# A change to a kernel

A Trainium2 kernel in raw Bass. Each change is traced through the code before it is run; then its result is given, and at the end why.

## The inputs

From the reference program:

~~~python
kernel_name = 'mk_seq_postln_d1_jaxref_r8_5413f3'
~~~

The reference program's inputs, by name, type and shape:

~~~text
L0_attn_x: float32 [4, 1024, 256]
L0_attn_Wq: float32 [256, 2048]
L0_attn_bq: float32 [2048]
L0_attn_Wk: float32 [256, 2048]
L0_attn_bk: float32 [2048]
L0_attn_Wv: float32 [256, 2048]
L0_attn_bv: float32 [2048]
L0_attn_Wo: float32 [2048, 256]
L0_attn_bo: float32 [256]
L0_ffn_w_gate: int8 [256, 1024]
L0_ffn_w_up: int8 [256, 1024]
L0_ffn_w_down: int8 [1024, 256]
L0_ffn_s_gate: float32 [1024]
L0_ffn_s_up: float32 [1024]
L0_ffn_s_down: float32 [256]
~~~

## The kernel

This version passes the check below. Parts that the changes do not touch are left out, as marked.

~~~python
import numpy as np
import concourse.bass as bass
from concourse import mybir
F32, F32R, BF16, I8 = mybir.dt.float32, mybir.dt.float32r, mybir.dt.bfloat16, mybir.dt.int8
ACT, ALU, AX = mybir.ActivationFunctionType, mybir.AluOpType, mybir.AxisListType
B, N, DIM = 4, 1024, 256
H, D = 16, 128
P = 128
KT = DIM // P
NT = N // P
GQ = 512
TPG = GQ // P
HEADS = B * H
PAIRS = HEADS // 2
INTER = 1024
JT = INTER // P
FG = B * N // GQ
SCALE = D ** -0.5
EPS = 1e-5
MASKED = -1e38
WQKV = 3 * KT * P
def layer(nc, x_rows, x_cols, w_heads, bias_qk, bias_v, wo_heads, bias_o, wg8, wu8, wd8, s_gate, s_up,
          s_down, rope_cos, rope_sin, ident_in, mask_in, out):
    def sb(name, shape, dt=F32):
        return nc.alloc_sbuf_tensor(name, shape, dt)
    def pb(name, cols):
        return nc.alloc_psum_tensor(name, [P, cols], F32)
    def sem(name):
        return nc.alloc_semaphore(name)
    recip_d = nc.dram_tensor("recip_d", (2, GQ), F32).ap()
    attn_d = nc.dram_tensor("attn_d", (B, P, NT, DIM), F32).ap()
    xT = sb("xT", [P, 2, KT, N], F32R)
    x_raw = sb("x_raw", [P, KT, N])
# ... lines 34 to 36 left out
    W = [sb(f"W{s}", [P, 2, 2, KT, P], F32R) for s in "AB"]
    WV = sb("WV", [P, 2, KT, 2, P], F32R)
    WO = sb("WO", [P, 2, 2, DIM], F32R)
    QK = [sb(f"QK{s}", [P, 2, 2, N], F32R) for s in "AB"]
    V = [sb(f"V{s}", [P, 2, NT, 2 * P], F32R) for s in "AB"]
    OT = [sb(f"OT{s}", [P, 2, N], F32R) for s in "AB"]
    prob_at = [[P * sum(TPG * g + z + 1 for z in range(i)) for i in range(TPG + 1)] for g in range(2)]
    prob = [sb(f"prob{g}", [P, prob_at[g][TPG]]) for g in range(2)]
    PT = sb("PT", [P, 2, 2, GQ], F32R)
    resid = sb("resid", [P, 2 * NT, DIM])
    cos_t = sb("cos_t", [P, N])
    sin_t = sb("sin_t", [P, N])
    proj = sb("proj", [P, 2, GQ])
    swap = sb("swap", [P, 2, GQ])
    rot = sb("rot", [P, 4, GQ])
    norm_o = sb("norm_o", [P, 2, GQ])
    recip_b = sb("recip_b", [P, 2, GQ])
    ident = sb("ident", [P, P])
    mask_row = sb("mask_row", [P, N], BF16)
    zeros = sb("zeros", [P, GQ], BF16)
    bqk = sb("bqk", [P, 2, H])
    bias_m = sb("bias_m", [P, 2, 2])
    bias_o_m = sb("bias_o_m", [P, 2])
    bv_t = sb("bv_t", [P, H])
    neg_max = sb("neg_max", [P, NT])
    row_sum = sb("row_sum", [P, NT])
    recip = sb("recip", [P, 2, TPG])
    w8, w32 = (x_raw[:, :, :].rearrange("p t n -> p (t n)")[:, 0:3 * KT * INTER // 4].bitcast(t)
               .rearrange("p (w n) -> p w n", w=3) for t in (I8, mybir.dt.int32))
    sg_t = sb("sg_t", [P, 2, JT])
    bo_b = sb("bo_b", [P, DIM])
    sd_b = sb("sd_b", [P, DIM])
    stats = sb("stats", [P, 2, TPG, 6])
    mv = sb("mv", [P, 2, TPG, 2])
    var_eps = sb("var_eps", [P, 2, TPG])
    rstd = sb("rstd", [P, 2, TPG])
    minus_half = sb("minus_half", [P, TPG])
    S = [pb("S0", N), pb("S1", N)]
    TP = [pb("TP0", GQ), pb("TP1", GQ)]
    O = pb("O", GQ)
    PJ = pb("PJ", GQ)
    v_psum = PJ[:, :].rearrange("p (t c) -> p t c", t=2)
    consts_in, resid_in, consts_ready = (sem(n) for n in ("consts_in", "resid_in", "consts_ready"))
    W_in, x_first, x_in = sem("W_in"), sem("x_first"), sem("x_in")
    WV_in, wv_hi, wv_lo = sem("WV_in"), sem("wv_hi"), sem("wv_lo")
    attn_out, attn_in, late_in = sem("attn_out"), sem("attn_in"), sem("late_in")
    WO_in = sem("WO_in")
    w_hi, w_lo, WO_hi, WO_lo = (sem(n) for n in ("w_hi", "w_lo", "WO_hi", "WO_lo"))
    x_hi, x_lo = sem("x_hi"), sem("x_lo")
    scored, transposed, attended, chunked, v_made, wo_made = (
        sem(n) for n in ("scored", "transposed", "attended", "chunked", "v_made", "wo_made"))
    exped, pt_hi, chunk_sb, rot_hi, v_hi, o_hi = (
        sem(n) for n in ("exped", "pt_hi", "chunk_sb", "rot_hi", "v_hi", "o_hi"))
    maxed, pt_lo, cos_done, rot_done, v_lo, o_norm, recip_ok, added = (
        sem(n) for n in ("maxed", "pt_lo", "cos_done", "rot_done", "v_lo", "o_norm", "recip_ok", "added"))
    bias_at, bias_o_at, o_biased = sem("bias_at"), sem("bias_o_at"), sem("o_biased")
    sin_done, rot_lo, o_lo = (sem(n) for n in ("sin_done", "rot_lo", "o_lo"))
    swapped = [sem("swapped0"), sem("swapped1")]
    recip_out = sem("recip_out")
    recip_in = [sem("recip_in0"), sem("recip_in1")]
    def n_scored(n, s):
        return 8 * n + (s + 1)
    def score_view(a, s):
        if s == TPG:
            return a.rearrange("p (b c) -> p b c", b=2)[:, :, 0:(s + 1) * P // 2]
        return a[:, 0:(s + 1) * P]
    def row_view(a, s):
        return a.rearrange("p (b c) -> p b c", b=2) if s == TPG else a
    def n_step(n, k):
        return 12 * n + (k + 1 - 8)
    def n_four(m, c):
        return 4 * m + (c + 1)
    def n_w(m, q):
        return 2 * m + (q + 1)
    def n_pair(n, par):
        return n + 2 if par == 0 else n + 1
    def n_v(n, par, i):
        return 2 * n_pair(n, par) + (i + 1)
    def n_v_all(head, par):
        return 2 * head + (4 if par == 0 else 2)
    def makes_v(n):
        return not (isinstance(n, int) and n >= HEADS - 2)
    def v_group(n, par, s):
        if isinstance(n, int) and n < 0:
            return s - 4 if s >= 4 else None
        return {5: 2 * par, 7: 2 * par + 1}.get(s) if makes_v(n) else None
    def n_x(b, half):
        return b * 2 + (half + 1)
    def qk_part(w):
        return w[:, 0:2 * KT * P].rearrange("p (q t c) -> p q t c", q=2, t=KT)
    def v_part(w):
        return w[:, :, 2 * KT * P:].rearrange("h p (t c) -> p h t c", t=KT)
    def by_head(part):
        return WV[:, part, :, :, :].rearrange("p t h c -> p h t c")
    def half_resid(b):
        return resid[:, bass.ds((b & 1) * NT, NT), :]
    def halves(a, part, half):
        return (a if part is None else a[:, part])[:, :, half * GQ:(half + 1) * GQ]
    def n_group(n, g):
        return 2 * n + (g + 1)
    def n_made(n, i):
        return 2 * (n - 2) + (i + 1)
    def n_added(n, i):
        return 2 * (n - 2) + (4 + i + 1)
    def wait(e, s, value):
        if not (isinstance(value, int) and value <= 0):
            e.wait_ge(s, value)
    def n_has(n, project):
        return project and not (isinstance(n, int) and n + 2 >= HEADS)
    def w_piece(n, s):
        return s - (4 if isinstance(n, int) and n < 0 else 2)
    def output_of(n, par, s, out_proj):
        if not out_proj:
            return None
        if par == 0:
            slots = {2: 0, 3: 1, 6: 2, 7: 3} if isinstance(n, int) and n == HEADS else {2: 0, 3: 1}
        else:
            slots = {1: 2, 2: 3}
        return (n - par, slots[s]) if s in slots else None
    def output_bank(s):
        return S[(s + 1) % 2][:, GQ:]
    def step(k):
        g, j = (1, k) if k < 8 else (0, k - 8)
        return g, j, max(0, j - TPG * g) * P
    def sequence_timelines(e, run):
        def four(first, next_x=None):
            run(first, 0, 0, True, True, True, True)
            run(first + 1, 1, 0, True, True, True, True)
            run(first + 2, 0, 1, True, True, True, True, next_x)
            run(first + 3, 1, 1, True, True, True, True, next_x)
        run(-1, 1, 1, False, False, True, False)
        run(0, 0, 0, True, False, True, False)
        run(1, 1, 0, True, True, True, False)
        run(2, 0, 1, True, True, True, True)
        run(3, 1, 1, True, True, True, True)
        with e.Fori(1, H // 4 - 1) as it:
            four(it * 4)
        with e.Fori(0, B - 1) as b:
            four(b * H + (H - 4), b + 1)
            with e.Fori(1, H // 4) as it:
                four(b * H + it * 4 + (H - 4))
        run(HEADS - 4, 0, 0, True, True, True, True)
        run(HEADS - 3, 1, 0, True, True, True, True)
        run(HEADS - 2, 0, 1, True, True, True, True)
        run(HEADS - 1, 1, 1, True, True, False, True)
        run(HEADS, 0, 0, False, True, False, True)
    free_v = [V[0][:, a, :, :].rearrange("p t d -> p (t d)") for a in range(2)]
    ffn_w = [xT[:, a, :, :].rearrange("p t n -> p (t n)") for a in range(2)] + [free_v[0]]
    x1T = [t.rearrange("p (a t q) -> p a t q", a=2, t=KT)
           for t in (free_v[1], OT[0][:, :, :].rearrange("p a n -> p (a n)"))]
    fuse = [q[:, :, :, :].rearrange("p a b n -> p (a b n)").rearrange("p (a j q) -> p a j q", a=2, q=GQ)
            for q in QK]
    fuse_f, silu = proj, swap
    down_s = norm_o[:, :, :].rearrange("p b (t c) -> p b t c", c=DIM)
    down_psum = [x[:, :].rearrange("p (t c) -> p t c", c=DIM) for x in (O, PJ)]
    x1 = rot[:, :, 0:DIM]
    w8_in, w_ready, half_in, x1_in = (sem(n) for n in ("w8_in", "w_ready", "half_in", "x1_in"))
    summed, measured, averaged, eps_in, powed = (
        [sem(f"{n}{w}") for w in (1, 2)] for n in ("summed", "measured", "averaged", "eps_in", "powed"))
    x1_done, y_done, out_done = (sem(n) for n in ("x1_done", "y_done", "out_done"))
    normalised = (x1_done, y_done)
    xt_up, xt_hi, xt_lo, gate_up, silued, fused, fuse_hi, fuse_lo, downed, down_read = (
        sem(n) for n in ("xt_up", "xt_hi", "xt_lo", "gate_up", "silued", "fused", "fuse_hi", "fuse_lo", "downed",
                         "down_read"))
    DOWN_AFTER = {0: [-2], 1: [-1], 2: [], 3: [0, 1], 4: [2], 5: [3], 6: [4], 7: [5]}
    late_rows = [p[:, 0:tiles * DIM].rearrange("p (t c) -> p t c", c=DIM) for p, tiles in ((prob[1], 12), (prob[0], 4))]
    def rows(g, t, count=1):
        if g < 2:
            held = resid[:, g * TPG + t:g * TPG + t + count, :]
        elif g < 5:
            held = late_rows[0][:, (g - 2) * TPG + t:(g - 2) * TPG + t + count, :]
        elif g == 5:
            held = late_rows[1][:, t:t + count, :]
        else:
            held = resid[:, (g - 4) * TPG + t:(g - 4) * TPG + t + count, :]
        return held.rearrange("p a c -> p (a c)")
    def groups(run):
        for g in range(FG):
            run(g, g % 2, g == 0, g < FG - 1)
    with nc.Block() as block:
        @block.sync
        def _(sp):
            for half, loaded in ((0, x_first), (1, x_in)):
                sp.dma_start(halves(x_raw, None, half), x_cols[0][:, :, half * GQ:(half + 1) * GQ].rearrange(
                    "t p n -> p t n")).then_inc(loaded, 16)
            for dst, src in ((bqk[:, :, :], bias_qk), (cos_t[:, :], rope_cos), (sin_t[:, :], rope_sin),
# ... lines 223 to 225 left out
                             (sd_b[:, :], s_down.to_broadcast([P, DIM]))):
                sp.dma_start(dst, src).then_inc(consts_in, 16)
            def run(n, par, vb, own, prev, project, out_proj, next_x=None):
                for s in range(8):
                    if project and s < 4:
                        m, c = n + 1, s
                        sp.wait_ge(chunk_sb, n_four(m, c))
                        for lo, hi in ((0, D // 2), (D // 2, 0)):
                            sp.dma_start(swap[lo:lo + D // 2, c % 2, :],
                                         proj[hi:hi + D // 2, c % 2, :]).then_inc(swapped[c % 2], 16)
                    if isinstance(n, int) and n == 0 and s == 6:
                        for b in range(2):
                            sp.dma_start(resid[:, b * NT:(b + 1) * NT, :], x_rows[b]).then_inc(resid_in, 16)
                    if isinstance(n, int) and n == HEADS - 2 and s == 0:
                        sp.wait_ge(x_lo, n_x(B - 1, 1))
                        for i, src in enumerate((wg8, wu8, wd8)):
                            sp.dma_start(w32[:, i, :], src).then_inc(w8_in, 16)
                    if prev and s in (1, 2):
                        reciprocals(n - 1, 1, s == 1)
                    if own and s in (4, 5):
                        reciprocals(n, 0, s == 4)
                    if s == 0 and par == 0 and next_x is not None:
                        sp.wait_ge(x_lo, n_x(next_x - 1, 1))
                        sp.dma_start(x_raw[:, :, :], x_cols[bass.ds(next_x, 1)].rearrange("b t p n -> p (b t) n")
                                     ).then_inc(x_in, 16)
            def reciprocals(n, g, out_part):
                if out_part:
                    sp.wait_ge(recip_ok, n_group(n, g))
                    sp.dma_start(recip_d[g].rearrange("(p t) -> p t", p=P), recip[:, g, :]
                                 ).then_inc(recip_out, 16)
                else:
                    sp.wait_ge(recip_out, 16 * n_group(n, g))
                    sp.dma_start(recip_b[:, g, :], recip_d[g:g + 1, :].to_broadcast([P, GQ])
                                 ).then_inc(recip_in[g], 16)
            sequence_timelines(sp, run)
            sp.wait_ge(transposed, n_step(HEADS, 7))
            sp.dma_start(late_rows[0][:, 0:NT, :], attn_d[1]).then_inc(late_in, 16)
            sp.dma_start(late_rows[0][:, NT:NT + TPG, :], attn_d[2][:, 0:TPG, :]).then_inc(late_in, 16)
            sp.dma_start(late_rows[1], attn_d[2][:, TPG:NT, :]).then_inc(late_in, 16)
            out_v = out.rearrange("(g t p) c -> g p t c", t=TPG, p=P)
            for g in range(FG):
                sp.wait_ge(y_done, 4 * g + 4)
                sp.dma_start(out_v[g], rows(g, 0, TPG).rearrange("p (t c) -> p t c", c=DIM)).then_inc(out_done, 16)
            sp.wait_ge(out_done, 16 * FG)
        @block.gpsimd
        def _(pool):
            def run(n, par, vb, own, prev, project, out_proj, next_x=None):
                m = n + 1
                for s in range(8):
                    if isinstance(n, int) and n == HEADS - 1 and s == 2:
                        inverse_root(0, 0)
                    if prev and par == 0 and s == 0:
                        pool.wait_ge(WO_hi, n >> 1)
                        nc.gpsimd.tensor_tensor(WO[:, :, 1, :], wo_raw[:, :, :], WO[:, :, 0, :].bitcast(F32),
                                                ALU.subtract).then_inc(WO_lo, 1)
                    if prev and s in (1, 7):
                        g = s // 4
                        q, o = (1 - par) , slice(g * GQ, (g + 1) * GQ)
                        pool.wait_ge(o_hi, n_group(n - 1, g))
                        nc.gpsimd.tensor_tensor(norm_o[:, g, :], norm_o[:, g, :],
                                                bias_o_m[:, q:q + 1].to_broadcast([P, GQ]),
                                                ALU.add).then_inc(o_biased, 1)
                        pool.wait_ge(o_biased, n_group(n - 1, g))
                        nc.gpsimd.tensor_tensor(OT[q][:, 1, o], norm_o[:, g, :], OT[q][:, 0, o].bitcast(F32),
                                                ALU.subtract).then_inc(o_lo, 1)
                    if project and 1 <= s < 5:
                        c = s - 1
                        pool.wait_ge(swapped[c % 2], 32 * (2 * m + (c // 2 + 1)))
                        half = slice((c // 2) * GQ, (c // 2 + 1) * GQ)
                        nc.gpsimd.tensor_tensor(swap[:, c % 2, :], swap[:, c % 2, :], sin_t[:, half],
                                                ALU.mult).then_inc(sin_done, 1)
                        pool.wait_ge(sin_done, n_four(m, c))
                        pool.wait_ge(cos_done, n_four(m, c))
                        nc.gpsimd.tensor_tensor(rot[:, c, :], rot[:, c, :], swap[:, c % 2, :],
                                                ALU.add).then_inc(rot_done, 1)
                    if next_x is not None and par == 0 and s in (2, 5):
                        half = s // 4
                        pool.wait_ge(x_hi, n_x(next_x, half))
                        nc.gpsimd.tensor_tensor(halves(xT, 1, half), halves(x_raw, None, half),
                                                halves(xT, 0, half).bitcast(F32), ALU.subtract).then_inc(x_lo, 1)
                    if project and 3 <= s < 7:
                        c = s - 3
                        pool.wait_ge(rot_hi, n_four(m, c))
                        half = slice((c // 2) * GQ, (c // 2 + 1) * GQ)
                        q = QK[1 - par]
                        nc.gpsimd.tensor_tensor(q[:, c % 2, 1, half], rot[:, c, :],
                                                q[:, c % 2, 0, half].bitcast(F32),
                                                ALU.subtract).then_inc(rot_lo, 1)
                    if n_has(n, project) and w_piece(n, s) in range(2):
                        w_low(n + 2, par, w_piece(n, s))
                    if par == 0 and s == 1 and own and makes_v(n):
                        pool.wait_ge(wv_hi, (n >> 1) + 2)
                        nc.gpsimd.tensor_tensor(by_head(1), wv_raw[:, :, :, :], by_head(0).bitcast(F32),
                                                ALU.subtract).then_inc(wv_lo, 1)
            def w_low(m, buf, q):
                pool.wait_ge(w_hi, n_w(m, q))
                nc.gpsimd.tensor_tensor(W[buf][:, q, 1, :, :], w_raw[:, q, :, :],
                                        W[buf][:, q, 0, :, :].bitcast(F32), ALU.subtract).then_inc(w_lo, 1)
# ... lines 324 to 329 left out
            def inverse_root(w, g):
                pool.wait_ge(eps_in[w], g + 1)
                wait(pool, normalised[w], TPG * g)
                nc.gpsimd.tensor_tensor(rstd[:, w, :], var_eps[:, w, :], minus_half[:, :], ALU.pow
                                        ).then_inc(powed[w], 1)
            sequence_timelines(pool, run)
            def group(g, par, first, more):
                for j in range(JT):
                    pool.wait_ge(fuse_hi, 8 * g + (j + 1))
                    nc.gpsimd.tensor_tensor(fuse[j % 2][:, 1, j // 2, :], fuse_f[:, j % 2, :],
                                            fuse[j % 2][:, 0, j // 2, :].bitcast(F32),
                                            ALU.subtract).then_inc(fuse_lo, 1)
                    if more and j == 1:
                        inverse_root(0, g + 1)
                    if not first and j == 4:
                        inverse_root(1, g - 1)
            groups(group)
            inverse_root(1, FG - 1)
        @block.scalar
        def _(act):
            copy = lambda o, i: nc.scalar.activation(o, i, ACT.Copy)
            act.dma_start(w_raw[:, :, :, :], qk_part(w_heads[0])).then_inc(W_in, 16)
            act.dma_start(wv_raw[:, :, :, :], v_part(w_heads[0:2])).then_inc(WV_in, 16)
            def x_high(b, half):
                if isinstance(b, int) and half == 0:
                    act.wait_ge(x_first, 16)
                else:
                    act.wait_ge(x_in, b * 16 + 16)
                copy(halves(xT, 0, half), halves(x_raw, None, half)).then_inc(x_hi, 1)
            def w_high(m, buf, q):
                act.wait_ge(W_in, 16 * (m + 1))
                copy(W[buf][:, q, 0, :, :].rearrange("p t c -> p (t c)"),
                     w_raw[:, q, :, :].rearrange("p t c -> p (t c)")).then_inc(w_hi, 1)
            def head_column(m):
                return slice(m % H, m % H + 1) if isinstance(m, int) else bass.ds(m & (H - 1), 1)
            def projection_bias(m, buf):
                nc.scalar.copy(bias_m[:, buf, :], bqk[:, :, head_column(m)].rearrange("p b h -> p (b h)")
                               ).then_inc(bias_at, 1)
            def load_w(m):
                act.wait_ge(w_lo, n_w(m - 1, 1))
                src = w_heads[m % H] if isinstance(m, int) else \
                    w_heads[bass.ds(m & (H - 1), 1), :, :].rearrange("b p n -> (b p) n")
                act.dma_start(w_raw[:, :, :, :], qk_part(src)).then_inc(W_in, 16)
            def wv_high(pair):
                act.wait_ge(WV_in, 16 * (pair + 1))
                wait(act, v_made, 4 * pair)
                copy(by_head(0), wv_raw[:, :, :, :]).then_inc(wv_hi, 1)
            def load_wv(n):
                act.wait_ge(wv_lo, (n >> 1) + 2)
                src = w_heads[(n + 4) % H:(n + 4) % H + 2] if isinstance(n, int) else \
                    w_heads.rearrange("(a h) p n -> a h p n", h=2)[bass.ds(((n >> 1) + 2) & (H // 2 - 1), 1)
                                                                   ].rearrange("a h p n -> (a h) p n")
                act.dma_start(wv_raw[:, :, :, :], v_part(src)).then_inc(WV_in, 16)
# ... lines 383 to 388 left out
            load_wv(-2)
            act.wait_ge(consts_ready, 1)
            projection_bias(0, 0)
            def run(n, par, vb, own, prev, project, out_proj, next_x=None):
                m, nxt = n + 1, 1 - par
                for s in range(8):
                    if s < 4:
                        if own:
                            softmax(n, s)
                        if project:
                            chunk_out(m, nxt, s)
                        if isinstance(n, int) and n == HEADS - 1:
                            ffn_weights(s)
                        if prev:
# ... lines 403 to 412 left out
                    if i is not None:
# ... lines 414 to 416 left out
                        copy(V[1 - vb][:, 0, 2 * i:2 * i + 2, :], v_psum).then_inc(v_hi, 1)
                    if isinstance(n, int) and n == HEADS and s == 4:
                        for t in range(TPG):
                            fixed_x1(0, t)
                    if prev and s in (0, 4):
                        g = s // 4
                        o = slice(g * GQ, (g + 1) * GQ)
                        act.wait_ge(o_norm, n_group(n - 1, g))
                        act.wait_ge(bias_o_at, n)
                        if not isinstance(n, int) or n > 2:
                            act.wait_ge(added, n_added(n, -1) if par == 0 else n_added(n - 1, 2 * g + 1))
                        nc.scalar.activation(OT[nxt][:, 0, o], norm_o[:, g, :], ACT.Identity,
                                             bias=bias_o_m[:, nxt:nxt + 1]).then_inc(o_hi, 1)
                    if isinstance(n, int) and n == HEADS and s == 5:
                        for t in range(KT):
                            x1T_high(0, 0, t)
                    if project and 3 <= s < 7:
                        c = s - 3
                        half = slice((c // 2) * GQ, (c // 2 + 1) * GQ)
                        act.wait_ge(rot_done, n_four(m, c))
                        copy(QK[nxt][:, c % 2, 0, half], rot[:, c, :]).then_inc(rot_hi, 1)
                    if n_has(n, project) and w_piece(n, s) in range(2):
                        w_high(n + 2, par, w_piece(n, s))
                    if par == 0 and s == 1 and own and makes_v(n):
                        wv_high((n >> 1) + 1)
                    if par == 0 and s == 5 and own and makes_v(n) and n_has(n + 2 if isinstance(n, int) else n, True):
                        load_wv(n)
                    if s == 5 and n_has(n, project):
                        projection_bias(n + 2, par)
                    if s == 5 and own:
                        wait(act, o_lo, n_group(n - 2, 1))
                        nc.scalar.copy(bias_o_m[:, par:par + 1], bv_t[:, head_column(n)]).then_inc(bias_o_at, 1)
                    if w_piece(n, s) == 3 and n_has(n + 1 if isinstance(n, int) else n, project):
                        load_w(n + 3)
                    if next_x is not None and par == 0 and s == 0:
# ... lines 452 to 454 left out
                    if next_x is not None and par == 1 and s == 3:
                        act.wait_ge(attn_out, next_x * 16)
                        act.dma_start(half_resid(next_x), x_rows[bass.ds(next_x, 1)].rearrange("b p t c -> (b p) t c")
                                      ).then_inc(resid_in, 16)
                    if isinstance(n, int) and n == HEADS - 2 and s == 0:
                        act.wait_ge(added, n_added(HEADS - H, 3))
                        act.dma_start(attn_d[B - 2], resid[:, 0:NT, :]).then_inc(attn_out, 16)
                    if isinstance(n, int) and n == HEADS - 2 and s == 6:
                        act.wait_ge(attn_out, 16 * B)
                        act.dma_start(resid[:, 0:NT, :], attn_d[0]).then_inc(attn_in, 16)
                    if s == 3 and par == 1 and own:
                        wait(act, WO_lo, (n - 1) >> 1)
                        pair = (n - 1) >> 1
                        src = wo_heads[pair % (H // 2)] if isinstance(n, int) else \
                            wo_heads[bass.ds(pair & (H // 2 - 1), 1), :, :].rearrange("b p n -> (b p) n")
                        act.dma_start(wo_raw[:, :, :], src.rearrange("p (h c) -> p h c", h=2)).then_inc(WO_in, 16)
                    if s == 7 and par == 1 and own:
                        wait(act, wo_made, 2 * (n - 1))
                        act.wait_ge(WO_in, 8 * (n + 1))
                        copy(WO[:, :, 0, :], wo_raw[:, :, :]).then_inc(WO_hi, 1)
            def probs_hi(n, k):
                g, j, c0 = step(k)
                act.wait_ge(transposed, n_step(n, k))
                wait(act, attended, n_step(n, k) - 2)
                copy(PT[:, k % 2, 0, c0:], TP[k % 2][:, c0:]).then_inc(pt_hi, 1)
            def softmax(n, s):
                g, i, cols = s // TPG, s % TPG, (s + 1) * P
                act.wait_ge(maxed, n_scored(n, s))
                wait(act, recip_ok, n_group(n - 1, g))
                row = prob[g][:, prob_at[g][i]:prob_at[g][i] + cols]
                nc.scalar.activation(row, row, ACT.Exp, bias=neg_max[:, s:s + 1], scale=-1.0,
                                     accum_out=row_sum[:, s:s + 1]).then_inc(exped, 1)
            def chunk_out(m, m_par, c):
                act.wait_ge(chunked, n_four(m, c))
                act.wait_ge(bias_at, m + 1)
                wait(act, rot_done, n_four(m, c) - 2)
                nc.scalar.activation(proj[:, c % 2, :], S[c % 2][:, GQ:], ACT.Identity,
                                     bias=bias_m[:, m_par, c % 2:c % 2 + 1],
                                     scale=SCALE if c % 2 == 0 else 1.0).then_inc(chunk_sb, 1)
            def ffn_weights(piece):
                i, cols = piece // 2, slice((piece % 2) * INTER, (piece % 2 + 1) * INTER)
                act.wait_ge(w8_in, 48)
                act.wait_ge(chunked, n_four(HEADS - 1, 3))
                copy(ffn_w[i][:, cols], w8[:, i, cols]).then_inc(w_ready, 1)
            def fixed_x1(g, t):
                act.wait_ge(x1_done, TPG * g + (t + 1))
                wait(act, xt_up, 2 * g)
                copy(x1[:, t, :], rows(g, t)).then_inc(x1_in, 1)
            def x1T_high(g, par, t):
                act.wait_ge(xt_up, KT * g + (t + 1))
                copy(x1T[par][:, 0, t, :], TP[t][:, :]).then_inc(xt_hi, 1)
            sequence_timelines(act, run)
# ... lines 507 to 518 left out
                    if more and j == 6:
                        for t in range(KT):
                            x1T_high(g + 1, 1 - par, t)
            groups(group)
        @block.vector
        def _(dve):
            sub = lambda o, a, b: nc.vector.tensor_tensor(o, a, b, ALU.subtract)
            dve.wait_ge(w_hi, 1)
            sub(W[0][:, 0, 1, :, :], w_raw[:, 0, :, :], W[0][:, 0, 0, :, :].bitcast(F32)).then_inc(w_lo, 1)
            for half in range(2):
                dve.wait_ge(x_hi, half + 1)
                sub(halves(xT, 1, half), halves(x_raw, None, half), halves(xT, 0, half).bitcast(F32)
                    ).then_inc(x_lo, 1)
                if half == 0:
                    dve.wait_ge(w_hi, 2)
                    sub(W[0][:, 1, 1, :, :], w_raw[:, 1, :, :], W[0][:, 1, 0, :, :].bitcast(F32)).then_inc(w_lo, 1)
                    dve.wait_ge(wv_hi, 1)
                    sub(by_head(1), wv_raw[:, :, :, :], by_head(0).bitcast(F32)).then_inc(wv_lo, 1)
            dve.wait_ge(consts_in, 16 * 10)
            nc.vector.tensor_scalar(bqk[:, 0, :], bqk[:, 0, :], SCALE, None, ALU.mult).then_inc(consts_ready, 1)
            nc.vector.memset(mask_row[:, 0:N - P], 0.0).then_inc(consts_ready, 1)
            nc.vector.tensor_copy(mask_row[:, N - P:], rot[:, 0, 0:P]).then_inc(consts_ready, 1)
            nc.vector.memset(zeros[:, :], 0.0).then_inc(consts_ready, 1)
            dve.wait_ge(consts_ready, 4)
            def run(n, par, vb, own, prev, project, out_proj, next_x=None):
                m, nxt = n + 1, 1 - par
                for s in range(8):
                    if isinstance(n, int) and n == 1 and s == 7:
                        dve.wait_ge(resid_in, 16 * 2)
                        nc.vector.memset(stats[:, 0, 0, :], 0.0).then_inc(added, 4)
                    if isinstance(n, int) and n == HEADS - 1:
                        if s == 0:
                            dve.wait_ge(attn_in, 16)
                            first_sums(0)
                        if s == 1:
                            moments(0, 0)
                        if s == 3:
                            normalise(0, 0)
                        if s == 5:
                            ffn_down_weights()
                    if isinstance(n, int) and n == HEADS and s == 5:
                        x1T_low(0, 0)
                    if own:
                        dve.wait_ge(scored, n_scored(n, s))
                        masked_scores(n, s)
                    if prev and s in (0, 4):
                        g = s // 4
                        dve.wait_ge(attended, n_step(n - 1, 11) if g == 0 else n_step(n, 7))
                        dve.wait_ge(recip_in[g], 16 * n)
                        wait(dve, o_lo, n_group(n - 1, g) - 2)
                        by_tile = lambda x: x.rearrange("d (t p) -> d t p", p=P)
                        nc.vector.tensor_tensor(by_tile(norm_o[:, g, :]), by_tile(O[:, :]),
                                                recip_b[:, g, :].rearrange("d (p t) -> d t p", p=P),
                                                ALU.mult).then_inc(o_norm, 1)
                    if s >= 4 and own:
                        probs_lo(n, s + 4)
                    i = v_group(n, par, s)
                    if i is not None:
                        dve.wait_ge(v_hi, n_v(n, par, i))
                        tiles = slice(2 * i, 2 * i + 2)
                        sub(V[1 - vb][:, 1, tiles, :], v_psum, V[1 - vb][:, 0, tiles, :].bitcast(F32)).then_inc(v_lo, 1)
                    done = output_of(n, par, s, out_proj)
                    if done:
                        add_output(s, *done)
                    if s < 4 and prev:
                        probs_lo(n, 2 * s)
                    if s < 3 and project:
                        rotate_cos(s, m)
                    if s < 4 and prev:
                        probs_lo(n, 2 * s + 1)
                    if s == 3 and project:
                        rotate_cos(s, m)
                    if own and s == 4:
                        reciprocal(n, 0)
                    if prev and s == 0:
                        reciprocal(n - 1, 1)
            def masked_scores(n, s):
                g, i, cols = s // TPG, s % TPG, (s + 1) * P
                wait(dve, transposed, n_step(n, 7) if g else n_step(n - 1, 11))
                wait(dve, exped, n_scored(n - 1, s))
                dve.nop(nofuse=True)
                nc.vector.tensor_tensor_reduce(row_view(prob[g][:, prob_at[g][i]:prob_at[g][i] + cols], s),
                                               score_view(S[s % 2], s), row_view(mask_row[:, N - cols:], s),
                                               -1.0, -MASKED, ALU.add, ALU.min,
                                               neg_max[:, s:s + 1]).then_inc(maxed, 1)
            def probs_lo(n, k):
                g, j, c0 = step(k)
                dve.wait_ge(pt_hi, n_step(n, k))
                sub(PT[:, k % 2, 1, c0:], TP[k % 2][:, c0:],
                    PT[:, k % 2, 0, c0:].bitcast(F32)).then_inc(pt_lo, 1)
            def add_output(s, n, i):
                dve.wait_ge(wo_made, n_made(n, i))
                dve.wait_ge(added, n_added(n, -1))
                if isinstance(n, int):
                    at = ((n - 2) // H % 2) * NT + 2 * i
                    into = resid[:, at:at + 2, :]
                else:
                    into = resid[:, bass.ds((((n - 2) >> 4) & 1) * NT + 2 * i, 2), :]
                if i == 0:
                    dve.wait_ge(resid_in, (((n - 2) >> 4) + 2) * 16)
                into = into.rearrange("p a c -> p (a c)")
                nc.vector.tensor_tensor(into, into, output_bank(s), ALU.add).then_inc(added, 1)
            def rotate_cos(c, m):
                half = slice((c // 2) * GQ, (c // 2 + 1) * GQ)
                dve.wait_ge(chunk_sb, n_four(m, c))
                wait(dve, rot_lo, n_four(m - 1, c))
                nc.vector.tensor_tensor(rot[:, c, :], proj[:, c % 2, :], cos_t[:, half],
                                        ALU.mult).then_inc(cos_done, 1)
            def reciprocal(n, g):
                dve.wait_ge(exped, n_scored(n, 4 * g + 3))
                wait(dve, recip_out, 16 * (n_group(n, g) - 2))
                nc.vector.reciprocal(recip[:, g, :], row_sum[:, 4 * g:4 * g + 4]).then_inc(recip_ok, 1)
            def ffn_down_weights():
                dve.wait_ge(w8_in, 48)
                dve.wait_ge(attended, n_step(HEADS - 1, 7))
                nc.vector.tensor_copy(ffn_w[2], w8[:, 2, :]).then_inc(w_ready, 1)
            def by_two(x):
                return x.unsqueeze(1).to_broadcast([P, 2, DIM])
            def moments(w, g):
                for t in range(TPG):
                    dve.wait_ge(summed[w], 2 * g + (t // 2 + 1))
                    wait(dve, averaged[w], TPG * g)
                    dve.nop(nofuse=True)
                    nc.vector.bn_stats(stats[:, w, t, :], rows(g, t)).then_inc(measured[w], 1)
                for t in range(TPG):
                    dve.wait_ge(measured[w], TPG * g + (t + 1))
                    wait(dve, normalised[w], TPG * g)
                    dve.nop(nofuse=True)
                    nc.vector.bn_aggr(mv[:, w, t, :], stats[:, w, t, :]).then_inc(averaged[w], 1)
                dve.wait_ge(averaged[w], TPG * g + TPG)
                wait(dve, powed[w], g)
                nc.vector.tensor_scalar(var_eps[:, w, :], mv[:, w, :, 1], EPS, None, ALU.add).then_inc(eps_in[w], 1)
            def normalise(w, g):
                dve.wait_ge(powed[w], g + 1)
                for t in range(TPG):
                    nc.vector.tensor_scalar(rows(g, t), rows(g, t), mv[:, w, t, 0:1], rstd[:, w, t:t + 1],
                                            ALU.subtract, ALU.mult).then_inc(normalised[w], 1)
            def first_sums(g):
                if g == 2:
                    dve.wait_ge(late_in, 48)
                if g == FG - 2:
                    dve.wait_ge(added, n_added(HEADS, 3))
                for pair in range(2):
                    two = rows(g, 2 * pair, 2)
                    nc.vector.tensor_tensor(two.rearrange("p (a c) -> p a c", a=2), two.rearrange(
                        "p (a c) -> p a c", a=2), by_two(bo_b[:, :]), ALU.add).then_inc(summed[0], 1)
            def down_scaled(g):
                for pair in range(2):
                    dve.wait_ge(downed, 8 * g + JT)
                    dve.wait_ge(summed[1], 2 * g)
                    nc.vector.tensor_tensor(down_s[:, pair, :, :], down_psum[pair], by_two(sd_b[:, :]),
                                            ALU.mult).then_inc(down_read, 1)
            def second_sums(g):
                for pair in range(2):
                    two = rows(g, 2 * pair, 2)
                    dve.wait_ge(down_read, 2 * g + (pair + 1))
                    dve.wait_ge(x1_done, TPG * g + TPG)
                    nc.vector.tensor_tensor(two, two, down_s[:, pair, :, :].rearrange("p t c -> p (t c)"),
                                            ALU.add).then_inc(summed[1], 1)
            def x1T_low(g, par):
                for t in range(KT):
                    dve.wait_ge(xt_hi, KT * g + (t + 1))
                    sub(x1T[par][:, 1, t, :], TP[t][:, :], x1T[par][:, 0, t, :].bitcast(F32)).then_inc(xt_lo, 1)
            sequence_timelines(dve, run)
            def group(g, par, first, more):
                for j in range(JT):
# ... lines 685 to 688 left out
                    wait(dve, fuse_lo, 8 * g + (j - 1))
                    nc.vector.scalar_tensor_tensor(fuse_f[:, j % 2, :], S[j % 2][:, GQ:], sg_t[:, 1, j:j + 1],
                                                   silu[:, j % 2, :], ALU.mult, ALU.mult).then_inc(fused, 1)
                    if more and j == 0:
# ... lines 693 to 711 left out
        def _(pe):
            mm = nc.tensor.matmul
            def run(n, par, vb, own, prev, project, out_proj, next_x=None):
# ... lines 715 to 731 left out
                def transposes(k):
                    g, j, c0 = step(k)
                    pe.wait_ge(exped, n_scored(n, 3) if g == 0 else n_scored(n - 1, 7))
                    wait(pe, pt_lo, n_step(n, k) - 2)
                    for i in range(c0 // P, TPG):
                        last = nc.tensor.transpose(TP[k % 2][:, i * P:(i + 1) * P],
                                                   prob[g][:, prob_at[g][i] + j * P:prob_at[g][i] + (j + 1) * P],
                                                   ident[:, :])
                    last.then_inc(transposed, 1)
                def attend(nn, k, who, buf):
                    g, j, c0 = step(k)
                    if j == 0:
                        head = nn - 1 if g else nn
                        pe.wait_ge(v_lo, n_v_all(head, who))
                        wait(pe, o_norm, n_group(head, g) - 1)
                    pe.wait_ge(pt_lo, n_step(nn, k))
                    v = V[buf][:, :, :, who * P:(who + 1) * P]
# ... lines 749 to 753 left out
                def chunk(c):
                    half = slice((c // 2) * GQ, (c // 2 + 1) * GQ)
                    if c < 2:
                        pe.wait_ge(w_lo, n_w(m, c))
# ... lines 758 to 763 left out
                    for i, (pw, px) in enumerate(((0, 0), (0, 1), (1, 0))):
                        for t in range(KT):
                            last = mm(S[c % 2][:, GQ:], W[nxt][:, c % 2, pw, t, :], xT[:, px, t, half],
                                      start=i == 0 and t == 0, stop=i == 2 and t == KT - 1)
                    last.then_inc(chunked, 1)
# ... lines 769 to 781 left out
                def output_read(s):
                    before = output_of(n, par, s - 1, out_proj)
                    if before:
                        pe.wait_ge(added, n_added(*before))
                def output(s, nn, i):
                    if i == 0:
                        pe.wait_ge(WO_lo, nn >> 1)
                    pe.wait_ge(o_lo, n_group(nn - 1, i // 2))
                    if project:
                        pe.wait_ge(chunk_sb, n_four(m, s - 1))
# ... lines 792 to 799 left out
                for s in range(8):
# ... lines 801 to 812 left out
                    elif prev and s < 4:
# ... lines 814 to 816 left out
                        transposes(2 * s + 1)
                    if isinstance(n, int) and n == HEADS and s == 5:
                        x1_transposes(0)
                    i = v_group(n, par, s)
# ... lines 821 to 831 left out
            def x1_transposes(g):
                pe.wait_ge(x1_in, g * TPG + TPG)
                wait(pe, xt_lo, 2 * g)
                for t in range(KT):
                    for i in range(TPG):
                        last = nc.tensor.transpose(TP[t][:, i * P:(i + 1) * P], x1[:, i, t * P:(t + 1) * P],
                                                   ident[:, :])
                    last.then_inc(xt_up, 1)
# ... lines 840 to 842 left out
            def down(g, j):
                pe.wait_ge(fuse_lo, 8 * g + (j + 1))
                if j == 0:
                    wait(pe, down_read, 2 * g)
                    for bank in (O, PJ):
                        mm(bank[:, :], zeros[:, 0:P], zeros[:, :], start=True, stop=False)
                for i in range(TPG):
                    for part in range(2):
                        last = mm(down_psum[i // 2][:, i % 2, :], fuse[j % 2][:, part, j // 2, i * P:(i + 1) * P],
                                  ffn_w[2].rearrange("p (j c) -> p j c", j=JT)[:, j, :],
                                  start=False, stop=j == JT - 1 and part == 1 and i % 2 == 1)
                last.then_inc(downed, 1)
# ... lines 855 to 877 left out
def rope_tables():
    inv = (1.0 / 10000.0 ** (np.arange(0, D, 2, dtype=np.float32) / np.float32(D))).astype(np.float32)
    f = (np.arange(N, dtype=np.float32)[:, None] * inv[None, :]).astype(np.float32)
    f = np.concatenate([f, f], axis=1).T.astype(np.float64)
    sign = np.where(np.arange(D) < D // 2, -1.0, 1.0)[:, None]
    return np.cos(f).astype(np.float32), (sign * np.sin(f)).astype(np.float32)
def kernel(**inputs):
    import concourse.bacc as _bacc
    from concourse.bass_utils import run_bass_kernel_spmd as _run
    a = {k.split("_", 1)[1]: np.asarray(v) for k, v in inputs.items()}
    x = a["attn_x"]
    cos, sin = rope_tables()
    def heads(w):
        return w.reshape(KT, P, H, P).transpose(2, 1, 0, 3)
    def words(w):
        return np.ascontiguousarray(w.transpose(1, 0, 2)).reshape(P, -1).view(np.int32)
# ... lines 894 to 915 left out
    for name, v in arrays.items():
        v = np.ascontiguousarray(v)
        feed[f"in_{name}"] = v
        args[name] = nc.dram_tensor(f"in_{name}", v.shape, mybir.dt.from_np(v.dtype), kind="ExternalInput").ap()
    args["out"] = nc.dram_tensor("out", (B * N, DIM), F32, kind="ExternalOutput").ap()
# ... lines 921 to 924 left out
~~~

## The check

Each version is built for the chip and then run in the instruction-level simulator with its race detector on. The run must end, and the outputs must be finite and agree with the reference within bounds. A version can fail by a data race, a semaphore race, a deadlock, NaN or inf, wrong values, a read of memory that it has not written, or a refusal by the build. The simulator fills memory that was never written with NaN and refuses most reads of bytes that still belong to an earlier tile. The race detector takes semaphore waits and drains, with what follows from them, as order. Queue order serves between TensorE's matmuls and transposes, except in the row-tile case below; on another engine it does not order a compute instruction's write after an earlier compute instruction's read, whatever the distance. It also counts as data races, when nothing orders them, two engines on one PSUM bank and 32-partition quadrant, reads included; two matmuls from different row tiles of one tiling mode into one bank and quadrant; and two Pool instructions in which different Q7 cores both read or both write the same 16 partitions, the cores being counted from each operand's start partition. A wait on an engine's compute instruction covers its earlier compute instructions. Most reads of SBUF or PSUM bytes last written under another tensor's name are refused, padding included.

## Change 1, to the kernel above

~~~diff
--- before.py
+++ after.py
@@ -60,7 +60,8 @@
     bv_t = sb("bv_t", [P, H])
     neg_max = sb("neg_max", [P, NT])
     row_sum = sb("row_sum", [P, NT])
-    recip = sb("recip", [P, 2, TPG])
+    recip = sb("recip", [P, 2, 32])
+    recip_t = sb("recip_t", [P, 2, 32])
     w8, w32 = (x_raw[:, :, :].rearrange("p t n -> p (t n)")[:, 0:3 * KT * INTER // 4].bitcast(t)
                .rearrange("p (w n) -> p w n", w=3) for t in (I8, mybir.dt.int32))
     sg_t = sb("sg_t", [P, 2, JT])
@@ -92,7 +93,7 @@
     bias_at, bias_o_at, o_biased = sem("bias_at"), sem("bias_o_at"), sem("o_biased")
     sin_done, rot_lo, o_lo = (sem(n) for n in ("sin_done", "rot_lo", "o_lo"))
     swapped = [sem("swapped0"), sem("swapped1")]
-    recip_out = sem("recip_out")
+    recip_out, recip_at = sem("recip_out"), sem("recip_at")
     recip_in = [sem("recip_in0"), sem("recip_in1")]
     def n_scored(n, s):
         return 8 * n + (s + 1)
@@ -169,11 +170,11 @@
         run(1, 1, 0, True, True, True, False)
         run(2, 0, 1, True, True, True, True)
         run(3, 1, 1, True, True, True, True)
-        with e.Fori(1, H // 4 - 1) as it:
+        for it in range(1, H // 4 - 1):
             four(it * 4)
-        with e.Fori(0, B - 1) as b:
+        for b in range(0, B - 1):
             four(b * H + (H - 4), b + 1)
-            with e.Fori(1, H // 4) as it:
+            for it in range(1, H // 4):
                 four(b * H + it * 4 + (H - 4))
         run(HEADS - 4, 0, 0, True, True, True, True)
         run(HEADS - 3, 1, 0, True, True, True, True)
@@ -251,10 +252,11 @@
             def reciprocals(n, g, out_part):
                 if out_part:
                     sp.wait_ge(recip_ok, n_group(n, g))
-                    sp.dma_start(recip_d[g].rearrange("(p t) -> p t", p=P), recip[:, g, :]
-                                 ).then_inc(recip_out, 16)
+                    for k in range(P // 32):
+                        sp.dma_start(recip_d[g].rearrange("(t k p) -> k t p", t=TPG, p=32)[k],
+                                     recip_t[32 * k:32 * k + TPG, g, :]).then_inc(recip_out, 16)
                 else:
-                    sp.wait_ge(recip_out, 16 * n_group(n, g))
+                    sp.wait_ge(recip_out, 64 * n_group(n, g))
                     sp.dma_start(recip_b[:, g, :], recip_d[g:g + 1, :].to_broadcast([P, GQ])
                                  ).then_inc(recip_in[g], 16)
             sequence_timelines(sp, run)
@@ -480,7 +482,7 @@
             def softmax(n, s):
                 g, i, cols = s // TPG, s % TPG, (s + 1) * P
                 act.wait_ge(maxed, n_scored(n, s))
-                wait(act, recip_ok, n_group(n - 1, g))
+                wait(act, recip_at, n_group(n - 1, g))
                 row = prob[g][:, prob_at[g][i]:prob_at[g][i] + cols]
                 nc.scalar.activation(row, row, ACT.Exp, bias=neg_max[:, s:s + 1], scale=-1.0,
                                      accum_out=row_sum[:, s:s + 1]).then_inc(exped, 1)
@@ -539,7 +541,8 @@
             nc.vector.memset(mask_row[:, 0:N - P], 0.0).then_inc(consts_ready, 1)
             nc.vector.tensor_copy(mask_row[:, N - P:], rot[:, 0, 0:P]).then_inc(consts_ready, 1)
             nc.vector.memset(zeros[:, :], 0.0).then_inc(consts_ready, 1)
-            dve.wait_ge(consts_ready, 4)
+            nc.vector.memset(recip[:, :, :], 0.0).then_inc(consts_ready, 1)
+            dve.wait_ge(consts_ready, 5)
             def run(n, par, vb, own, prev, project, out_proj, next_x=None):
                 m, nxt = n + 1, 1 - par
                 for s in range(8):
@@ -566,9 +569,7 @@
                         dve.wait_ge(attended, n_step(n - 1, 11) if g == 0 else n_step(n, 7))
                         dve.wait_ge(recip_in[g], 16 * n)
                         wait(dve, o_lo, n_group(n - 1, g) - 2)
-                        by_tile = lambda x: x.rearrange("d (t p) -> d t p", p=P)
-                        nc.vector.tensor_tensor(by_tile(norm_o[:, g, :]), by_tile(O[:, :]),
-                                                recip_b[:, g, :].rearrange("d (p t) -> d t p", p=P),
+                        nc.vector.tensor_tensor(norm_o[:, g, :], O[:, :], recip_b[:, g, :],
                                                 ALU.mult).then_inc(o_norm, 1)
                     if s >= 4 and own:
                         probs_lo(n, s + 4)
@@ -626,8 +627,11 @@
                                         ALU.mult).then_inc(cos_done, 1)
             def reciprocal(n, g):
                 dve.wait_ge(exped, n_scored(n, 4 * g + 3))
-                wait(dve, recip_out, 16 * (n_group(n, g) - 2))
-                nc.vector.reciprocal(recip[:, g, :], row_sum[:, 4 * g:4 * g + 4]).then_inc(recip_ok, 1)
+                wait(dve, recip_ok, n_group(n, g) - 2)
+                nc.vector.reciprocal(recip[:, g, 0:TPG], row_sum[:, 4 * g:4 * g + 4]).then_inc(recip_at, 1)
+                dve.wait_ge(recip_at, n_group(n, g))
+                wait(dve, recip_out, 64 * (n_group(n, g) - 2))
+                nc.vector.transpose(recip_t[:, g, :], recip[:, g, :]).then_inc(recip_ok, 1)
             def ffn_down_weights():
                 dve.wait_ge(w8_in, 48)
                 dve.wait_ge(attended, n_step(HEADS - 1, 7))
~~~

### Trace

1. The diff, hunk by hunk.
 - SBUF: `recip` grows from [P,2,4] to [P,2,32]; `recip_t` [P,2,32] is new.
 - Semaphore `recip_at` is new.
 - `sequence_timelines`: three `e.Fori` loops become Python `range` loops, so `n`, `b` and `next_x` become ints on every engine.
 - SP `reciprocals`: one DMA becomes four from `recip_t`, into `recip_d[g]` in a new order; the wait is 64 per group.
 - ACT `softmax`: waits on `recip_at` in place of `recip_ok`.
 - DVE preamble: a memset of `recip`, and a wait of 5 on `consts_ready`.
 - DVE normalisation: plain 2-D operands, no permuting view.
 - DVE `reciprocal`: writes four columns, then a transpose into `recip_t`.

2. Space. Tensors printed before the change: 16384 xT, 8192 x_raw, 8192 W, 4096 WV, 4096 WO, 32768 QK, 32768 V, 16384 OT, 18432 prob, 8192 PT, 16384 resid, 8192 cos/sin, 8192 proj/swap, 8192 rot, 4096 norm_o, 4096 recip_b, 512 ident, 2048 mask_row, 1024 zeros: 202240 bytes. The small ones come to 2760. `w_raw`, `wv_raw` and `wo_raw` are declared in left-out lines; the views copied into them need 2048 each, 6144. Together 211144; the change adds 224 + 256 = 480, giving 211624. The Trainium skill gives about 208 KiB usable, 212992. It fits by about 1.2 KiB, if nothing else is declared unseen.

3. Does the layout still carry the right numbers? The VectorE transpose works on independent 32×32 blocks, as the Trainium skill states. So `recip_t[32k+t, g, p] = recip[32k+p, g, t]`. The DMA for k takes rows 32k..32k+3, shape [4,32], to `"(t k p) -> k t p"`[k], shape [4,32], address t*128 + 32k + p. That is tile t, query 32k+p, the column order of `O`. For t=1, k=2, p=5 the address is 197, and `O` column 197 is tile 1, query 69 = 32*2+5. The direct multiply by `recip_b` is correct.

4. Who writes columns 4..31 of `recip` before the transpose reads them? The memset of `recip[:, :, :]`, the fifth increment of `consts_ready`, and DVE waits for 5. Rows of `recip_t` outside the four used are written by the same transpose. ACT's wait of 1 on `consts_ready` is still met by the first increment from one engine, and the bias scaling remains first. No NaN comes from here.

5. DVE `reciprocal`, write after read on `recip`. For (n,g) the count is G = 2n+g+1. First trips: G=1 waits nothing, G=2 nothing; G=3 waits `recip_ok` 1, the transpose that read the same g. Middle, n=30,g=0: G=61, waits 59. Last, n=63,g=1: G=128, waits 126. Then `recip_at` G orders the transpose after the reciprocal, and `recip_out` 64*(G-2) frees `recip_t`. Closed.

6. Can `recip_out` be met by mixed increments? SP issues four DMAs for G, then waits 64*G before the next group's DMAs: s=1 and s=2 for group 1, s=4 and s=5 for group 0. Thus no later group's increments can help fill 64*G. The last value is 8192. No printed limit is exceeded.

7. ACT overwrites `row_sum` with the next head's sums after `recip_at`, which the reciprocal increments on completion; only that instruction reads `row_sum`. The transpose does not. Order holds. `recip_d[g]` is rewritten only after `recip_ok`, and DVE had waited `recip_in[g]` 16*n in the preceding normalisation, so the DRAM read is finished.

8. Now the unrolling. Which tests on `isinstance` change branch? Unrolled heads run 4..59, so `n == HEADS-2`, `n == HEADS-1`, `n == HEADS`, and `n >= HEADS-2` never fire early. `n > 2` is true. `load_wv`: (n+4)%16 equals 2*(((n>>1)+2)&7) for even n. `add_output`: ((n-2)//16 %2)*8 agrees with the shift form. `load_w`: m%H agrees with m&15. `bass.ds(next_x, 1)` with an int still names one batch. These agree.

9. Another test: `x_high(b, half)` has `if isinstance(b, int) and half == 0: act.wait_ge(x_first, 16)`, else `act.wait_ge(x_in, b * 16 + 16)`. Before, only batch 0 was an int; `next_x` was a loop value and took the else branch. Now `next_x` is 1, 2 or 3, an int. What orders half 0 then?

10. At head 14 (`run(first + 2, 0, 1, ..., next_x)`, par 0, s=0), SP waits `x_lo` 2 and starts the DMA of all of `x_raw` from `x_cols[1]`, incrementing `x_in` to 32. ACT's half 0 must produce `x_hi` 3, since Pool waits `x_hi` n_x(1,0)=3 at s=2. `x_high` is the only printed producer of `x_hi`; its call with `next_x` lies in left-out lines, though the else branch with `b*16+16` exists only for that use. With b=1, half=0 ACT waits `x_first` 16, already reached at the kernel's start. Its copy reads `halves(x_raw, None, 0)` without any wait on `x_in` 32.

11. Does something else close it? Half 1 does wait `x_in` 32, but its call must come later, since its `x_hi` value is the later one. ACT's other printed waits on DMAs in these heads concern other data; `attn_out` does not cover `x_in`. `recip_at`, `maxed` and `rot_done` derive from DMAs issued on SP, but the values that ACT waits for ahead of this copy at s=2 come from DMAs that SP issued before this refill. So the DMA write and ACT's read of the same bytes are unordered.

12. Weighing. Transpose, counts, space and memset close. The unordered read of `x_raw` half 0 at batches 1 to 3 exists on every schedule, and a race detector reports it whatever the timing; stale batch values would be the consequence. The residual doubt is the unseen call site. Forecast: a data race on `x_raw`.

Verdict before the run: it fails with a data race (chance of passing: 7 in 100).

### Result

The version failed with a data race.

~~~text
RaceCondition: Single-core race (core 0)
READ(x_raw) without proper synchronization with prior op WRITE(x_raw) that updates x_in to 32, but this READ only waited on x_in >= 16. The prior op is SDMA packets on HWDGE queue of SP (qSPDynamicHW) engines 0,1,2,3,4,5,6,7,8,9,10,11,12,13,14,15 (#271 on engine 0).
Prior Instruction I-439 :  SP DMACopy wait:S[x_lo]>=2 out=[dt.float32@x_raw_set:[[2048, 128], [1024, 2], [1, 1024]]] in=[dt.float32@in_x_cols_set+262144:[[1024, 128], [131072, 2], [1, 1024]]] queue=qSPDynamicHW mode=Copy oob_is_err=True cce_op=AluOpType.bypass single_packet=False ant_dge_precooked=True  update:S[x_in]+=16
Current Instruction I-6246 : ACT Activation wait:S[x_first]>=16 out=[dt.float32r@xT_set:[[4096, 128], [1024, 2], [1, 512]]] in=[dt.float32@x_raw_set:[[2048, 128], [1024, 2], [1, 512]], 0, 1, 0] func=ActivationFunctionType.Copy  update:S[x_hi]++1
~~~

## Trying a fix

Steps 9 to 11 found this: I-439, the SP refill of `x_raw`, lifts `x_in` to 32, while I-6246, the ACT copy of half 0, waits only `x_first` 16. The repair limits that branch to batch 0, so batches 1 to 3 wait `x_in` at `b * 16 + 16`.

~~~diff
--- before.py
+++ after.py
@@ -354,5 +354,5 @@
             act.dma_start(wv_raw[:, :, :, :], v_part(w_heads[0:2])).then_inc(WV_in, 16)
             def x_high(b, half):
-                if isinstance(b, int) and half == 0:
+                if isinstance(b, int) and b == 0 and half == 0:
                     act.wait_ge(x_first, 16)
                 else:
~~~

Batches 1, 2 and 3 now wait `x_in` 32, 48 and 64 before either half is copied, as the loop version did; batch 0 keeps `x_first`. SP starts each refill only after `x_lo` for the previous batch, so the counts cannot run ahead and no wait cycle arises. The other printed `isinstance` tests agree for heads 4 to 59. What remains is a similar test in a left-out line, or a later fault that the early stop hid. Chance of passing: 85 in 100.

The patched version passed the check.

The pass confirms that the `x_in` waits for batches 1 to 3 close the race and that no second fault was hidden behind it; the patched version was not run on a chip. The patch cures the fault and adds no order beyond need, since one SP load fills both halves. All of the change stays, and the printed lines show no other place to mend. The unrolling and the transpose were not tested apart.

## Why change 1 failed

The rule is that a reader of DMA data must be ordered after the completion of the load that wrote it, for which the load's full count serves, by its own wait or through a chain of waits; an earlier load's count does not order it after a later load. All of a load's data has landed only at that full count. Before the change `next_x` was a loop value under `Fori`, so the else branch supplied this wait. A chip could copy the previous batch's columns, or a mixture, into `xT`, so it could be harmed too (not run).

The trace in hindsight. Steps 9 and 10 decided it, and their conclusion holds. Step 10 rested on left-out lines for the `x_high` call with `next_x`; the message confirms that call. One clause of step 10 is false: the else branch does not exist only for `next_x`, since half 1 of batch 0 takes it too and waits `x_in` 16, the wait that the message names. The patched version settles, for the checker, the doubts closed in steps 2 to 8: space, the 32×32 block layout, the `recip` memset, the counts of 64 and the other `isinstance` tests, since it passes with all of that unchanged. No second fault was named.

To carry over. When a runtime loop becomes a Python loop, evaluate every `isinstance(..., int)` test with the new integers, and check that a branch meant for the first trip alone does not drop a later trip's semaphore wait.
